# A change to a kernel

A Trainium2 kernel in raw Bass for eight cores. Each change is traced through the code before it is run; then its result is given, and at the end why.

## The inputs

From the reference program:

~~~python
kernel_name = 'mk_seq_postln_d1_jaxref_r4_e8eba2'
~~~

The reference program's inputs, by name, type and shape, before any split over the cores:

~~~text
L0_attn_x: float32 [1, 4096, 512]
L0_attn_Wq: float32 [512, 512]
L0_attn_Wk: float32 [512, 512]
L0_attn_Wv: float32 [512, 512]
L0_attn_Wg: float32 [512, 512]
L0_attn_Wp: float32 [512, 512]
L0_ffn_W_up: float32 [2048, 512]
L0_ffn_W_gate: float32 [2048, 512]
L0_ffn_W_down: float32 [512, 2048]
~~~

## The kernel

This version passes the check below. Parts that the changes do not touch are left out, as marked.

~~~python
from contextlib import ExitStack
import numpy as np
import concourse.bass as bass
import concourse.mybir as mybir
from concourse.alu_op_type import AluOpType as ALU
ACT = mybir.ActivationFunctionType
AX = mybir.AxisListType
F32 = mybir.dt.float32
F32R = mybir.dt.float32r
F16 = mybir.dt.float16
F8 = mybir.dt.float8e4
P = 128
CORES = 8
TOKENS, D, E = 4096, 512, 2048
KT = D // P
ET = E // P
OWN = TOKENS // CORES
TT = OWN // P
PREFIX = (TOKENS - OWN) // P
BLOCK_OF_CORE = (7, 5, 2, 0, 6, 4, 3, 1)
FIRST = 4
PAIRS = (PREFIX - FIRST) // 2
HALF = D // 2
X_SLOTS = 2
KV_SLOTS = 4
T_SLOTS = 4
PIECE = 1024
MATS = 3
PER_MAT = D * E // (P * PIECE)
PIECES = MATS * PER_MAT
RESIDENT = 4
SPARE = 4
WARM_UP = 9
TAIL = 10
WHOLE = 2
# ... lines 36 to 41 stand in the diff
ROW_SCALE = 64.0
H_SCALE = 8.0
RMS_EPS = float(np.finfo(np.float32).eps)
LN_EPS = 1e-5
NORM_FLOOR = 1e-30
QUANT_EPS = 1e-8
V_, K_ = range(2)
UP, GATE = range(2)
PARTS = ((0, 0), (0, 1), (1, 0))
EARLY = [("fv", t) for t in range(FIRST)] + [("fk", t) for t in range(FIRST)]
PLAIN = [(kind, c) for c in range(FIRST, FIRST + 2) for kind in ("pk", "pv")]
OWNED = [(kind, m) for kind in ("k", "v", "q", "g", "s") for m in range(4)]
FULL = EARLY + PLAIN + OWNED
def chunks_of(q):
    return FIRST + 2 * q, FIRST + 2 * q + 1
def quarters(q):
    a, b = chunks_of(q)
    return [("pk", a), ("pv", b), ("pv", a), ("pk", b)]
PAIRED = [use for q in range(1, PAIRS) for use in quarters(q)]
SPLIT = ([("fv", 0), ("fv", 1)] + EARLY[FIRST:] + [("fv", 2), ("fv", 3)] + PLAIN + PAIRED
         + [use for use in OWNED if use[0] != "g"])
ORDER_FULL = {use: n + 1 for n, use in enumerate(FULL)}
ORDER_SPLIT = {use: n + 1 for n, use in enumerate(SPLIT)}
BY_ROWS = [use for use in SPLIT if use[0] not in ("k", "q") and use not in PAIRED]
# ... lines 66 to 73 stand in the diff
K_A, V_B, V_A, K_B = range(4)
def product(q, name):
    return len(PRODUCTS) * (q - 1) + PRODUCTS.index(name) + 1
def quarter(q, which):
    return 4 * (q - 1) + which + 1
def added(q, which):
    return 3 * (q - 1) + (K_A, V_B, K_B).index(which) + 1
def snapshot(q, name):
    return 3 * (q - 1) + ("P1", "P6", "P5").index(name) + 1
def x_split(q):
    return 1 + 2 * q
def scaled(use):
    return use[0] in ("k", "q", "g")
def parts_of_chunk(c):
    kinds = ("fk", "fv") if c < FIRST else ("pk", "pv")
    return max(ORDER_SPLIT[kind, c] for kind in kinds)
STREAM = RESIDENT + SPARE
CODED_FROM = [STREAM + 1, STREAM + 2]
LOADS = ([(t, t) for t in range(8)] + [(16, STREAM)]
         + [(8, 0), (9, 1), (10, 2), (11, 3), (14, 0), (15, 1), (12, 4), (13, 5), (8, 4), (9, 5)]
         + [(t, STREAM) for t in range(2 * PER_MAT + 1, PIECES)]
         + [(t, STREAM + 1 + (t - 2 * PER_MAT) % 3) for t in range(2 * PER_MAT, PIECES)])
# ... lines 96 to 98 left out
LATE_CODES = [9] + list(range(2 * PER_MAT, PIECES))
SUM_ORDER = [t for q in range(PAIRS) for t in SUMS[q]]
# ... lines 101 to 107 left out
def first_load(t):
    return min(n for n, load in enumerate(LOADS) if load[0] == t)
def last_load(t):
    return max(n for n, load in enumerate(LOADS) if load[0] == t)
def earlier_in_slot(n):
    return [i for i in range(n) if LOADS[i][1] == LOADS[n][1]]
def freed_in(n):
    t = LOADS[n][0]
    uses = SUMS if last_load(t) != n else CODES
    return min((q for q in uses if t in uses[q]), default=PAIRS)
def loads_at(q):
    return [n for n in range(len(LOADS)) if earlier_in_slot(n) and freed_in(earlier_in_slot(n)[-1]) == q]
def build(nc, x_first, x_rows, x_pairs, x_own_t, x_own_rows, w_vk, w_late, w_ffn, out):
    ctx = ExitStack()
    def sem(name):
        return ctx.enter_context(nc.semaphore(name))
    def sb(name, shape, dt, where=ctx):
        return where.enter_context(nc.sbuf_tensor(name, shape, dt))
    def overlay(*lives):
        made = []
        for n, life in enumerate(lives):
            stack = ctx if n == len(lives) - 1 else ExitStack()
            made.append([sb(*buffer, stack) for buffer in life])
            if stack is not ctx:
                stack.close()
        return made
    causal = sb("causal", [P, P], F32)
    ident = sb("ident", [P, P], F32)
    ones = sb("ones", [P, P], F32)
# ... lines 137 to 149 stand in the diff
    scale = sb("scale", [P, MATS], F32)
    thr = sb("thr", [P, MATS], F32)
    nthr = sb("nthr", [P, MATS], F32)
    ffn_scale = sb("ffn_scale", [P, 6], F32)
    stats = sb("stats", [P, TT, 6], F32)
    ln = sb("ln", [P, TT, 2], F32)
    rstd = sb("rstd", [P, TT], F32)
    shift = sb("shift", [P, TT], F32)
    stats2 = sb("stats2", [P, TT + 1, 6], F32)
    ln2 = sb("ln2", [P, TT, 2], F32)
    rstd2 = sb("rstd2", [P, TT], F32)
    (raw_vk, raw_first), (_, stage_e), (codes,) = overlay(
        [("raw_vk", [P, KT, 2, D], F32), ("raw_first", [P, KT, FIRST * P], F32)],
# ... lines 163 to 190 left out
    (x_early,), (_, odd_raw), (x_odd, stage_s), (_, stage_c), (gateT, sT) = overlay(
        [("x_early", [P, 2, KT, FIRST * P], F32R)],
# ... lines 193 to 205 left out
    below = sb("below", [P, PIECE], F16)
    (magnitudes,), (rms_row,) = overlay([("magnitudes", [P, PIECE], F16)], [("rms_row", [P, OWN], F32)])
    state = [ctx.enter_context(nc.psum_tensor(f"state{t}", [P, D], F32)) for t in range(4)]
    work = [ctx.enter_context(nc.psum_tensor(f"work{t}", [P, D], F32)) for t in range(4)]
# ... lines 210 to 225 left out
        return stage_d[:] if s == STREAM + 3 else stage_c[:, s - STREAM - 1, :]
    def bank(use):
        kind, n = use
        if kind == "fk":
            return state[n]
        if kind == "fv":
            return work[n]
        if use in PLAIN:
            return work[PLAIN.index(use)]
        return work[(ORDER_OWN[use] + 3) % 4]
# ... lines 236 to 243 stand in the diff
        return OWN - P * use[1] if use[0] == "s" else D
    def parts_of(use, part):
        kind, n = use
        if kind == "k":
            return kT[:, part, n, :]
        if kind == "q":
            return qT[:, part, n, :]
        if kind == "v":
            return v_own[:, n, part, :]
        if kind == "s":
            return score_parts(n, part)
        return kv_parts[:, n % KV_SLOTS, kind in ("fv", "pv"), part, :]
    def score_parts(j, part):
        first = sum(OWN - P * i for i in range(j))
        return sT[:, part, first:first + OWN - P * j]
    warm_ready, ones_ready, consts_ready, fill_done = (sem(n) for n in ("warm_ready", "ones_ready", "consts_ready", "fill_done"))
    first_loaded = [sem(f"first_loaded{k}") for k in range(KT)]
    vk_loaded = [[sem(f"vk_loaded{k}_{n}") for n in range(2)] for k in range(KT)]
    x_loaded = [sem(f"x_loaded{s}") for s in range(X_SLOTS)]
# ... lines 263 to 269 stand in the diff
    late_loaded = [sem(f"late_loaded{s}") for s in range(LATE_SLOTS)]
# ... lines 271 to 278 stand in the diff
    xhi_ready, xlo_ready = sem("xhi_ready"), sem("xlo_ready")
    chunk_done, state_done = sem("chunk_done"), sem("state_done")
    abs_done, msum_ready, msum_all_ready, thr_ready = (sem(n) for n in ("abs_done", "msum_ready", "msum_all_ready", "thr_ready"))
    small, scales_ready = sem("small"), sem("scales_ready")
    below_ready, piece_coded = sem("below_ready"), sem("piece_coded")
    kvhi_ready, kvlo_ready = sem("kvhi_ready"), sem("kvlo_ready")
    o_done, gated, oghi_ready, oglo_ready = (sem(n) for n in ("o_done", "gated", "oghi_ready", "oglo_ready"))
    wp_done, u_ready, stats_ready, mean_ready, var_ready, rstd_ready, shift_ready, y_ready, last_var_ready, last_y_ready = (
        sem(n) for n in ("wp_done", "u_ready", "stats_ready", "mean_ready", "var_ready", "rstd_ready", "shift_ready", "y_ready", "last_var_ready", "last_y_ready"))
    yT_done, yThi_ready, yTlo_ready = sem("yT_done"), sem("yThi_ready"), sem("yTlo_ready")
    y_copied, y_combined, y_thi_ready, y_tlo_ready, s_codes_ready = (
        sem(n) for n in ("y_copied", "y_combined", "y_thi_ready", "y_tlo_ready", "s_codes_ready"))
    ffn_done = {name: sem(f"ffn_done_{name}") for name in PRODUCTS}
    ffn_kept = {name: sem(f"ffn_kept_{name}") for name in ("P1", "P6", "P5")}
    up0_added, gate1_added, gate0_added, up0_silu, up1_silu = (
        sem(n) for n in ("up0_added", "gate1_added", "gate0_added", "up0_silu", "up1_silu"))
    up_done, gate_done, down_done = sem("up_done"), sem("gate_done"), sem("down_done")
    silu_ready, h_ready, hhi_ready, hlo_ready = (sem(n) for n in ("silu_ready", "h_ready", "hhi_ready", "hlo_ready"))
    z_ready, stats2_ready, mean2_ready, centred, var2_ready, rstd2_ready = (
        sem(n) for n in ("z_ready", "stats2_ready", "mean2_ready", "centred", "var2_ready", "rstd2_ready"))
# ... lines 299 to 307 stand in the diff
    def wait_rows(engine, n):
        engine.wait_ge(rows_loaded[n % X_SLOTS], 16 * (n // X_SLOTS + 1))
    def wait_x(engine, q):
        engine.wait_ge(x_loaded[q % X_SLOTS], 16 * (q // X_SLOTS + 1))
    def wait_piece(engine, n):
        engine.wait_ge(piece_loaded[LOADS[n][1]], 16 * (len(earlier_in_slot(n)) + 1))
    def wait_late(engine, n):
        engine.wait_ge(late_loaded[n % LATE_SLOTS], 16 * (n // LATE_SLOTS + 1))
    block = ctx.enter_context(nc.Block())
    @block.sync
    def _(sp):
# ... lines 319 to 326 left out
        def load_piece(n):
            t, slot = LOADS[n]
            if earlier_in_slot(n):
# ... lines 330 to 333 left out
                else:
                    sp.wait_ge(abs_done, summed(old))
# ... lines 336 to 364 left out
        for q in range(PAIRS):
            if 0 < q and q + 3 < PAIRS:
                load_rows(q + 5)
            if 0 < q and q + 2 < PAIRS:
                load_x(q + 2)
            if q == PAIRS - 2:
                sp.wait_ge(xlo_ready, 2 * (PAIRS - 1))
                sp.dma_start(rows_own[:], x_own_rows).then_inc(rows_own_loaded, 16)
                sp.wait_ge(ssq_ready, PREFIX)
# ... lines 374 to 379 left out
        sp.wait_ge(product_done, product(PAIRS - 1, "P4"))
        sp.wait_ge(abs_done, PIECES)
        for n in range(2):
            load_piece(first_late_code + n)
        sp.wait_ge(quarter_added, added(PAIRS - 1, K_B))
# ... lines 385 to 387 left out
        for n in loads_at(PAIRS):
# ... lines 389 to 393 left out
            sp.dma_start(out[tt], y32[:, tt, :]).then_inc(out_stored, 16)
        sp.wait_ge(out_ready, TT)
        sp.dma_start(out[TT - 1][:, LAST_PARTS[0]], y32[:, TT - 1, LAST_PARTS[0]]).then_inc(out_stored, 16)
        sp.wait_ge(out_stored, 16 * TT)
        sp.wait_ge(last_stored, 16)
    @block.tensor
    def _(pe):
        def passes(dst, lhs, rhs, start, stop):
            for n, (a, b) in enumerate(PARTS):
                mm = pe.matmul(dst, lhs(a), rhs(b), start=start and n == 0, stop=stop and n == 2, skip_group_check=True)
# ... lines 404 to 419 stand in the diff
                    mm = pe.matmul(bank((kind, t))[:], x_early[:, a, k, t * P:(t + 1) * P], w_kv[:, n, b, k, :],
                                   start=k == 0 and (a, b) == PARTS[0], stop=k == KT - 1 and (a, b) == PARTS[-1], skip_group_check=True)
                if k == KT - 1 and parts[-1] == PARTS[-1]:
                    mm.then_inc(bank_full, 1)
        def project(kind, n, c):
            pe.wait_ge(bank_read, ORDER_ROWS["fv", PLAIN.index((kind, c))])
            for k in range(KT):
                tile = k if c == FIRST else KT + (k + 2) % KT
                block, first = tile // 2, tile % 2 * P
                mm = passes(bank((kind, c))[:], lambda a: x_even[:, a, block, first:first + P],
                            lambda b: w_kv[:, n, b, k, :], k == 0, k == KT - 1)
            mm.then_inc(bank_full, 1)
        def multiply(q, dst, block, other, start=True):
            for k in range(2):
                mm = passes(dst[:], lambda a: x_parts(q)[:, a, block, k * P:(k + 1) * P], lambda b: other(b, k), start and k == 0, k == 1)
            mm.then_inc(product_done, 1)
        def k_rows(first):
            return lambda b, k: w_kv[:, K_, b, first + k, :]
        def v_rows(first):
# ... lines 439 to 457 stand in the diff
            pe.wait_ge(lo_ready, parts_of_chunk(c))
            for t in tiles:
                mm = passes(state[t][:], lambda a: kv_parts[:, c % KV_SLOTS, 0, a, t * P:(t + 1) * P],
                            lambda b: kv_parts[:, c % KV_SLOTS, 1, b, :], c == 0, c == PREFIX - 1)
                if c == PREFIX - 1:
                    mm.then_inc(state_done, 1)
                elif t == KT - 1:
                    mm.then_inc(chunk_done, 1)
        def pair(q):
            last_a, last_b = chunks_of(q - 1)
            pe.wait_ge(xlo_ready, x_split(q) - 1)
            pe.wait_ge(x_scaled, q)
            multiply(q, bank_y(q), A11, k_rows(0))
            if q == 1:
                pe.wait_ge(bank_read, ORDER_ROWS["pk", FIRST])
# ... lines 473 to 480 stand in the diff
            pe.wait_ge(tlo_ready, 2)
            multiply(q, bank_y(q), S2, of_t(T2), start=False)
            if q == 1:
                pe.wait_ge(bank_read, ORDER_ROWS["pk", FIRST + 1])
                pe.wait_ge(tlo_ready, 3)
            else:
                pe.wait_ge(quarter_added, added(q - 1, K_B))
            multiply(q, bank_z, S3, of_t(T3))
            add_to_state(last_b, range(1))
            pe.wait_ge(snapshot_taken, snapshot(q, "P6"))
            multiply(q, bank_y(q), S1, of_t(T1), start=False)
            add_to_state(last_b, range(1, KT))
            pe.wait_ge(snapshot_taken, snapshot(q, "P5"))
            multiply(q, bank_y(q), S4, v_rows(2), start=False)
# ... lines 495 to 498 left out
        def own_transposed(kind, weight, m, needed=None):
            free_bank((kind, m))
            for k in range(KT):
                if needed is not None and m == 0:
                    pe.wait_ge(latelo_ready, needed + k // 2 + 1)
                mm = passes(bank((kind, m))[:], lambda a: weight[:, a, k, m * P:(m + 1) * P], lambda b: x_own[:, b, k, :],
                            k == 0, k == KT - 1)
            mm.then_inc(bank_full, 1)
        def own_v(t):
            free_bank(("v", t))
            for k in range(KT):
                mm = passes(bank(("v", t))[:], lambda a: x_own[:, a, k, t * P:(t + 1) * P], lambda b: w_kv[:, V_, b, k, :],
                            k == 0, k == KT - 1)
            mm.then_inc(bank_full, 1)
        def scores(j):
            free_bank(("s", j))
            for m in range(KT):
                if j == 0:
                    pe.wait_ge(lo_ready, ORDER_SPLIT["q", m])
                mm = passes(bank(("s", j))[:, 0:OWN - P * j], lambda a: kT[:, a, m, j * P:(j + 1) * P],
                            lambda b: qT[:, b, m, j * P:OWN], m == 0, m == KT - 1)
            mm.then_inc(bank_full, 1)
# ... lines 521 to 523 left out
        def own_values(m):
            for j in range(TT):
                if m == 0:
                    pe.wait_ge(lo_ready, ORDER_SPLIT["s", j])
                mm = passes(state[m][:, j * P:OWN], lambda a: v_own[:, j, a, m * P:(m + 1) * P],
                            lambda b: score_parts(j, b), False, j == TT - 1)
            mm.then_inc(o_done, 1)
        pe.wait_ge(ones_ready, 1)
        for _ in range(WARM_UP):
            pe.matmul(state[0][:, 0:P], ones[:], ones[:], start=True, stop=True, skip_group_check=True)
# ... lines 534 to 538 left out
            pe.wait_ge(wlo_ready, 2 * k + 1)
            early("fv", V_, k, PARTS[1:])
            pe.wait_ge(whi_ready, 2 * k + 2)
            early("fk", K_, k, PARTS[:1])
            pe.wait_ge(wlo_ready, 2 * k + 2)
            early("fk", K_, k, PARTS[1:])
        a, b = chunks_of(0)
        pe.wait_ge(xlo_ready, x_split(0))
        project("pk", K_, a)
        project("pv", V_, a)
# ... lines 549 to 566 stand in the diff
        own_transposed("k", w_kv[:, K_], 1)
        add_to_state(PREFIX - 1)
        for m in range(2, KT):
            own_transposed("k", w_kv[:, K_], m)
        for t in range(TT):
            own_v(t)
        for m in range(KT):
            own_transposed("q", w_q, m, WQ)
        for m in range(KT):
            own_transposed("g", w_g, m, WG)
# ... lines 577 to 582 left out
        def project_out(tt, k):
            mm = passes(work[tt][:], lambda a: ogT[:, a, k, tt * P:(tt + 1) * P], lambda b: w_out[:, b, k, :],
                        k == 0, k == KT - 1)
            if k == KT - 1:
                mm.then_inc(wp_done, 1)
        def transpose_y(tt):
            pe.wait_ge(*((last_y_ready, 1) if tt == TT - 1 else (y_ready, tt + 1)))
            for k in range(KT):
                mm = pe.transpose(work[tt][:, k * P:(k + 1) * P], y32[:, tt, k * P:(k + 1) * P], ident[:])
            mm.then_inc(yT_done, 1)
# ... lines 593 to 609 left out
        def expand(t, which, first=0, last=TT - 1):
            dst, done = (state[t % 2], up_done) if which == UP else (state[2 + t % 2], gate_done)
            cols = slice(first * P, (last + 1) * P)
            for k in range(KT):
                for part in range(2):
                    mm = pe.matmul(dst[:, cols], codes[:, which * ET + t, k * P:(k + 1) * P], yT[:, part, k, cols],
                                   start=part == 0 and k == 0, stop=part == 1 and k == KT - 1, skip_group_check=True)
            if last == TT - 1:
                mm.then_inc(done, 1)
        def contract(t, dst, tt, cols=slice(0, D)):
            for part in range(2):
                mm = pe.matmul(dst, hT[:, part, t, tt * P:(tt + 1) * P], codes[:, 2 * ET + t, cols],
                               start=t == 0 and part == 0, stop=t == ET - 1 and part == 1, skip_group_check=True)
            if t == ET - 1:
                mm.then_inc(down_done, 1)
# ... lines 625 to 641 left out
        def ffn_multiply(s, name, dst, block, other, start=True):
            for n in range(2):
                for k in range(2):
                    for part in range(2):
                        first = n == 0 and k == 0 and part == 0
                        mm = pe.matmul(dst[:, n * HALF:(n + 1) * HALF], block(WHOLE + 2 * s + n, k), other(part, k),
                                       start=start and first, stop=k == 1 and part == 1, skip_group_check=True)
            mm.then_inc(ffn_done[name], 1)
# ... lines 650 to 653 left out
        def y_block(half, tokens):
            return lambda part, k: yT[:, part, 2 * half + k, tokens * HALF:(tokens + 1) * HALF]
# ... lines 656 to 740 left out
    def _(act):
# ... lines 742 to 747 left out
        def split_late(n):
            wait_late(act, n)
            ks = slice(2 * (n % 2), 2 * (n % 2) + 2)
# ... lines 751 to 753 left out
            elif n < WP:
                act.wait_ge(product_done, product(PAIRS - 1, "P4"))
# ... lines 756 to 760 left out
        def function_of(use):
            kind, n = use
            if kind == "g":
                wait_bank_read(act, use)
                act.activation(gateT[:, n, :], gateT[:, n, :], ACT.Tanh, scale=0.5).then_inc(function_done, 1)
                return
            e, cols = ORDER_SPLIT[use], columns(use)
            if scaled(use):
                wait_bank_read(act, use)
                act.activation(slot32(use), slot32(use), ACT.Silu).then_inc(function_done, 1)
                act.wait_ge(function_done, ORDER_COLUMNS[use])
            else:
                act.wait_ge(bank_full, ORDER_FULL[use])
                if e > T_SLOTS:
                    act.wait_ge(lo_ready, e - T_SLOTS)
                if kind == "s":
                    act.activation(slot32(use)[:, 0:cols], bank(use)[:, 0:cols], ACT.Copy).then_inc(bank_read, 1)
# ... lines 778 to 785 stand in the diff
            elif kind == "k":
                act.wait_ge(chunk_done, PREFIX - 2)
            elif kind == "v":
                act.wait_ge(state_done, KT)
            elif kind == "q":
                act.wait_ge(product_done, product(PAIRS - 1, "P4"))
            elif kind == "s":
                act.wait_ge(piece_coded, PIECES)
            act.activation(parts_of(use, 0), slot32(use)[:, 0:cols], ACT.Copy).then_inc(hi_ready, 1)
        def silu_of(q, which):
            use = quarters(q)[which]
            act.wait_ge(rest_ready, q)
            if which == V_A:
                act.wait_ge(product_done, product(q, "P3"))
                act.wait_ge(lo_ready, ORDER_SPLIT[use] - T_SLOTS)
                src = bank_y(q)[:]
            else:
                act.wait_ge(quarter_added, added(q, which))
                src = slot32(use)
            act.activation(slot32(use), src, ACT.Silu, scale=rest[:, use[1]:use[1] + 1]).then_inc(quarter_silu, 1)
        def high_of(q, which):
            use = quarters(q)[which]
            act.wait_ge(quarter_silu, quarter(q, which))
            act.wait_ge(chunk_done, use[1] - KV_SLOTS + 1)
            act.activation(parts_of(use, 0), slot32(use), ACT.Copy).then_inc(hi_ready, 1)
        def keep(q, name, dst):
# ... lines 812 to 814 left out
            elif name == "P6" and q > 1:
                act.wait_ge(quarter_added, added(q - 1, K_B))
            elif name == "P5":
                act.wait_ge(quarter_added, added(q, K_A))
            act.activation(dst[:], bank_y(q)[:], ACT.Copy).then_inc(snapshot_taken, 1)
        def square_x(q):
            for c in chunks_of(q):
# ... lines 822 to 827 left out
        def wait_x_parts(q):
            if q == 1:
                act.wait_ge(bank_full, len(EARLY))
            elif q == 2:
# ... lines 832 to 834 left out
        def split_x(q):
            act.wait_ge(x_scaled, q)
# ... lines 837 to 842 left out
        def sum_piece(t):
            wait_piece(act, first_load(t))
            act.wait_ge(abs_done, summed(t) - 1)
            if summed(t) == PIECES:
                act.wait_ge(ssq_own_ready, TT)
            act.activation(magnitudes[:], slot_of_piece(LOADS[first_load(t)][1]), ACT.Abs, accum_out=asum[:, t:t + 1]).then_inc(abs_done, 1)
        def square_own(t):
            act.wait_ge(rows_own_loaded, 16)
            act.wait_ge(abs_done, PIECES - 1)
            act.wait_ge(ssq_own_ready, t)
            act.activation(magnitudes[:, 0:D], rows_own[:, t, :], ACT.Square, accum_out=ssq_own[:, t:t + 1]).then_inc(ssq_own_ready, 1)
        act.wait_ge(warm_ready, 1)
        act.activation(warm[:], warm[:], ACT.Silu).then_inc(warm_ready, 1)
# ... lines 856 to 860 left out
        for use in SPLIT[:2]:
            function_of(use)
        square_x(0)
        for use in SPLIT[2:2 + FIRST]:
            function_of(use)
        square_x(1)
        for use in SPLIT[2 + FIRST:2 * FIRST]:
# ... lines 868 to 878 left out
        for q in range(1, PAIRS):
# ... lines 880 to 886 left out
            if q + 2 < PAIRS:
                square_x(q + 2)
            if q + 1 < PAIRS:
# ... lines 890 to 894 left out
            if q + 1 < PAIRS:
                split_combined(q + 1)
            else:
                for t in range(TT // 2, TT):
                    square_own(t)
                act.wait_ge(ssq_own_ready, TT)
# ... lines 901 to 908 left out
            if q == PAIRS - 1:
                split_late(XO + 1)
            silu_of(q, V_A)
            high_of(q, V_A)
        silu_of(PAIRS - 1, K_B)
        high_of(PAIRS - 1, K_B)
# ... lines 915 to 919 left out
        for n, use in enumerate(("v", t) for t in range(TT)):
# ... lines 921 to 938 left out
        def norm_y(tt):
            act.wait_ge(shift_ready, tt + 1)
            act.activation(y32[:, tt, :], u32[:, tt, :], ACT.Identity, scale=rstd[:, tt:tt + 1],
                           bias=shift[:, tt:tt + 1]).then_inc(y_ready, 1)
        def high_y(tt):
            act.wait_ge(yT_done, tt + 1)
            act.activation(yT[:, 0, :, tt * P:(tt + 1) * P], work[tt][:].rearrange("p (k t) -> p k t", k=KT), ACT.Copy,
                           scale=ROW_SCALE).then_inc(yThi_ready, 1)
# ... lines 947 to 949 left out
        def high_y_t(n):
            act.wait_ge(y_combined, 7 + n)
            act.activation(y_t[:, 0, 2 * n:2 * n + 2], y_t_raw[:, 2 * n:2 * n + 2], ACT.Copy, scale=ROW_SCALE).then_inc(y_thi_ready, 1)
# ... lines 953 to 961 left out
        def silu_whole(t):
# ... lines 963 to 965 left out
            act.activation(silu_u[:, t % 2, :], state[t % 2][:], ACT.Silu, scale=ffn_scale[:, 0:1]).then_inc(silu_ready, 1)
# ... lines 967 to 972 left out
        def ffn_keep(s, name):
# ... lines 974 to 978 left out
            elif name == "P6":
# ... lines 980 to 987 left out
        def silu_up0(s):
            act.wait_ge(up0_added, s + 1)
            u = u_pair[:, s % 2, :, 0:HALF]
            act.activation(u, u, ACT.Silu, scale=ffn_scale[:, 0:1]).then_inc(up0_silu, 1)
        def silu_up1(s):
# ... lines 993 to 995 left out
            act.activation(u_pair[:, s % 2, :, HALF:D], ffn_banks(s)[0][:].rearrange("p (n t) -> p n t", n=2), ACT.Silu,
                           scale=ffn_scale[:, 0:1]).then_inc(up1_silu, 1)
# ... lines 998 to 1021 left out
        act.activation(last, last, ACT.Copy, scale=rstd2[:, TT - 1:TT]).then_inc(last_half_ready, 1)
# ... lines 1023 to 1025 left out
    def _(dve):
# ... lines 1027 to 1034 left out
        def low_late(n):
            ks = slice(2 * (n % 2), 2 * (n % 2) + 2)
# ... lines 1037 to 1040 left out
        def scale_bank(use):
            kind, n = use
            dve.wait_ge(bank_full, ORDER_FULL[use])
            if kind != "g":
                dve.wait_ge(lo_ready, ORDER_SPLIT[use] - T_SLOTS)
            dve.tensor_tensor(gateT[:, n, :] if kind == "g" else slot32(use), bank(use)[:], rms_row[:],
                              ALU.mult).then_inc(bank_scaled, 1)
        def low_part(use):
            kind, n = use
            e, cols = ORDER_SPLIT[use], columns(use)
            if kind == "s":
                wait_bank_read(dve, use)
                diagonal = slot32(use)[:, 0:P]
                dve.tensor_tensor(diagonal, diagonal, causal[:], ALU.mult).then_inc(masked, 1)
            dve.wait_ge(hi_ready, e)
            dve.tensor_tensor(parts_of(use, 1), slot32(use)[:, 0:cols], parts_of(use, 0).bitcast(F32),
                              ALU.subtract).then_inc(lo_ready, 1)
        def low_plain():
            dve.wait_ge(xhi_ready, 1)
# ... lines 1060 to 1070 stand in the diff
            a11, a12, a22, a21 = (raw[:, n * HALF:(n + 1) * HALF] for n in range(4))
            s1, s2, s3, s4 = (combined_raw(q)[:, n - S1, :] for n in (S1, S2, S3, S4))
            if q == 1:
                dve.wait_ge(bank_full, len(EARLY))
            elif q == 2:
                dve.wait_ge(bank_full, len(EARLY) + len(PLAIN))
            else:
                dve.wait_ge(product_done, product(q - 2, "P4"))
            dve.wait_ge(x_scaled, q)
            dve.tensor_tensor(s1, a22, a21, ALU.add).then_inc(combined, 1)
# ... lines 1081 to 1094 left out
        def low_t(n):
            dve.wait_ge(traw_ready, 4)
            dve.wait_ge(thi_ready, n + 1)
            dve.tensor_tensor(w_t[:, 1, n], t_raw[:, n], w_t[:, 0, n].bitcast(F32), ALU.subtract).then_inc(tlo_ready, 1)
        def add_up(q, which):
# ... lines 1100 to 1104 left out
            dve.tensor_tensor(slot32(use), src[:], kept[:], ALU.add).then_inc(quarter_added, 1)
        def sum_of_mat(m):
            dve.wait_ge(abs_done, max(summed(t) for t in range(PER_MAT * m, PER_MAT * (m + 1))))
            dve.tensor_reduce(msum[:, m:m + 1], asum[:, PER_MAT * m:PER_MAT * (m + 1)], AX.X, ALU.add).then_inc(msum_ready, 1)
        def thresholds(m):
            col = slice(m, m + 1)
            dve.wait_ge(msum_all_ready, m + 1)
            dve.tensor_scalar(scale[:, col], msum_all[:, col], 1.0 / (D * E), QUANT_EPS, ALU.mult, ALU.add).then_inc(small, 1)
            dve.wait_ge(small, m + 1)
            dve.tensor_scalar(thr[:, col], scale[:, col], 0.5, None, ALU.mult).then_inc(thr_ready, 1)
            dve.tensor_scalar(nthr[:, col], scale[:, col], -0.5, None, ALU.mult).then_inc(thr_ready, 1)
# ... lines 1116 to 1126 left out
        def ffn_scales():
            dve.reciprocal(ffn_scale[:, 3:4], scale[:, 0:1]).then_inc(small, 1)
            dve.tensor_tensor(ffn_scale[:, 4:5], scale[:, 0:1], scale[:, 1:2], ALU.mult).then_inc(small, 1)
            dve.tensor_scalar(ffn_scale[:, 0:1], scale[:, 0:1], 1.0 / ROW_SCALE, None, ALU.mult).then_inc(scales_ready, 1)
            dve.wait_ge(small, MATS + 2)
            dve.tensor_scalar(ffn_scale[:, 1:2], ffn_scale[:, 3:4], 1.0 / (H_SCALE * ROW_SCALE), None, ALU.mult).then_inc(scales_ready, 1)
            dve.tensor_tensor(ffn_scale[:, 5:6], ffn_scale[:, 4:5], scale[:, 2:3], ALU.mult).then_inc(small, 1)
            dve.wait_ge(small, MATS + 3)
            dve.tensor_scalar(ffn_scale[:, 2:3], ffn_scale[:, 5:6], H_SCALE, None, ALU.mult).then_inc(scales_ready, 1)
        dve.memset(ones[:], 1.0).then_inc(ones_ready, 1)
# ... lines 1137 to 1142 stand in the diff
        for use in SPLIT[:2 * FIRST]:
# ... lines 1144 to 1149 stand in the diff
        combine_x(1)
        low_part(PLAIN[2])
        low_x(1)
        low_t(2)
# ... lines 1154 to 1159 stand in the diff
                low_part(quarters(q - 1)[V_A])
                low_part(quarters(q - 1)[K_B])
            add_up(q, K_A)
            if q + 1 < PAIRS:
                scale_x(q + 1)
                combine_x(q + 1)
            low_part(quarters(q)[K_A])
            if q + 1 < PAIRS:
                low_x(q + 1)
            for m in CODED_FROM:
# ... lines 1170 to 1172 left out
                code_piece(t)
            add_up(q, V_B)
            if q + 1 < PAIRS:
                low_combined(q + 1)
            if q == PAIRS - 1:
                low_late(XO)
                low_late(XO + 1)
            for t in CODES.get(q, [])[1:]:
                code_piece(t)
            low_part(quarters(q)[V_B])
# ... lines 1183 to 1195 stand in the diff
        scale_bank(("k", 1))
        low_part(("k", 0))
        code_piece(LATE_CODES[0])
        scale_bank(("k", 2))
        low_part(("k", 1))
        thresholds(2)
        scale_bank(("k", 3))
        low_part(("k", 2))
        low_part(("k", 3))
        code_piece(LATE_CODES[1])
# ... lines 1206 to 1271 left out
        def combine_y(half, first):
            cols = slice(half * P, (half + 1) * P)
            (b11, b12), (b21, b22) = ([y_columns[:, 2 * n:2 * n + 2, t * HALF + cols.start:t * HALF + cols.stop] for t in range(2)]
                                      for n in range(2))
            t1, t2, t3, t4 = (y_t_raw[:, n, :, cols] for n in range(4))
# ... lines 1277 to 1341 left out
        def low_pair(s):
            ts = slice(WHOLE + 2 * s, WHOLE + 2 * s + 2)
# ... lines 1344 to 1355 left out
        def add_ffn(n, src, tt, cols):
            z = y32[:, tt, cols]
# ... lines 1358 to 1362 left out
        def norm_out(tt, parts, cols):
# ... lines 1364 to 1367 left out
            if cols.stop < D:
                left = y32[:, tt, cols.stop:D]
                dve.tensor_scalar(left, left, ln2[:, tt, 0:1], None, ALU.subtract).then_inc(centred, 1)
            dve.wait_ge(rstd2_ready, tt + 1)
            dve.tensor_scalar(y32[:, tt, cols], y32[:, tt, cols], ln2[:, tt, 0:1], rstd2[:, tt:tt + 1], ALU.subtract,
                              ALU.mult).then_inc(out_ready, 1)
        for tt in range(TT - 1):
            add_ffn(tt, work[tt][:], tt, slice(0, D))
            norm_out(tt, 1, slice(0, D))
        for n, half in enumerate(LAST_PARTS):
# ... lines 1378 to 1380 left out
    def _(pool):
        pool.memset(causal[:], 1.0).then_inc(fill_done, 1)
        pool.memset(ident[:], 0.0).then_inc(fill_done, 1)
# ... lines 1384 to 1386 left out
        pool.affine_select(out=ident[:], in_=ident[:], compare_op=ALU.not_equal, fill=1.0, base=0, pattern=[[1, P]],
                           channel_multiplier=-1).then_inc(consts_ready, 1)
        pool.wait_ge(consts_ready, 4)
        def rms_of(first, last, done):
            cols = slice(first, last)
            pool.wait_ge(ssq_ready, last)
            pool.tensor_scalar(ssq[:, cols], ssq[:, cols], 1.0 / D, RMS_EPS, ALU.mult, ALU.add).then_inc(rms_eps_ready, 1)
            pool.wait_ge(rms_eps_ready, done)
            pool.tensor_tensor(rms[:, cols], ssq[:, cols], minus_half[:, 0:last - first], ALU.pow).then_inc(rms_ready, 1)
        def norms_of(q):
            first, last = FIRST + 2 * q, FIRST + 2 * q + 2
# ... lines 1398 to 1408 stand in the diff
            t1, t2, t3, t4 = (t_raw[:, n] for n in range(4))
            pool.tensor_tensor(t1, top[1], top[0], ALU.subtract).then_inc(traw_ready, 1)
            pool.tensor_tensor(t3, bottom[1], top[1], ALU.subtract).then_inc(traw_ready, 1)
            rms_of(FIRST, FIRST + 2, 2)
            pool.wait_ge(traw_ready, 1)
            pool.tensor_tensor(t2, bottom[1], t1, ALU.subtract).then_inc(traw_ready, 1)
            norms_of(1)
            pool.wait_ge(traw_ready, 3)
            pool.tensor_tensor(t4, bottom[0], t2, ALU.subtract).then_inc(traw_ready, 1)
# ... lines 1418 to 1428 stand in the diff
                    pool.partition_all_reduce(msum_all[:, m:m + 1], msum[:, m:m + 1], P, bass.bass_isa.ReduceOp.add).then_inc(msum_all_ready, 1)
# ... lines 1430 to 1436 stand in the diff
            ts = slice(WHOLE + 2 * s, WHOLE + 2 * s + 2)
            (a11, a12), (a21, a22) = ([codes[:, which * ET + ts.start:which * ET + ts.stop, half * HALF:(half + 1) * HALF] for half in range(2)]
                                      for which in (UP, GATE))
            s1, s2, s3, s4 = (s_codes[:, n, 2 * s:2 * s + 2, :] for n in range(4))
            pool.tensor_tensor(s1, a21, a22, ALU.add, saturate=False).then_inc(s_codes_ready, 1)
            pool.tensor_tensor(s3, a11, a21, ALU.subtract, saturate=False).then_inc(s_codes_ready, 1)
            pool.wait_ge(s_codes_ready, 4 * s + 1)
            pool.tensor_tensor(s2, s1, a11, ALU.subtract, saturate=False).then_inc(s_codes_ready, 1)
            pool.wait_ge(s_codes_ready, 4 * s + 3)
            pool.tensor_tensor(s4, a12, s2, ALU.subtract, saturate=False).then_inc(s_codes_ready, 1)
        pool.wait_ge(piece_coded, PIECES)
# ... lines 1448 to 1451 left out
        for tt in range(TT - 1):
# ... lines 1453 to 1455 left out
            pool.tensor_tensor(rstd[:, tt:tt + 1], ln[:, tt, 1:2], minus_half[:, 0:1], ALU.pow).then_inc(rstd_ready, 1)
# ... lines 1457 to 1459 left out
        pool.tensor_tensor(rstd[:, TT - 1:TT], ln[:, TT - 1, 1:2], minus_half[:, 0:1], ALU.pow).then_inc(rstd_ready, 1)
# ... lines 1461 to 1463 left out
        for tt in range(TT):
            pool.wait_ge(var2_ready, tt + 1)
            pool.tensor_tensor(rstd2[:, tt:tt + 1], ln2[:, tt, 1:2], minus_half[:, 0:1], ALU.pow).then_inc(rstd2_ready, 1)
    ctx.close()
def kernel(**inputs):
# ... lines 1469 to 1483 left out
    def x_of(block):
        own = x[block * OWN:(block + 1) * OWN]
        earlier = np.zeros((PREFIX * P, D), x.dtype)
        count = block * OWN
        earlier[slice(0, count) if block >= CORES // 2 else slice(PREFIX * P - count, PREFIX * P)] = x[:count]
        first, pairs = earlier[:FIRST * P], earlier[FIRST * P:].reshape(PAIRS, 2, P, KT, P).transpose(0, 4, 1, 3, 2)
        pairs = np.stack([pairs[:, :, 0], pairs[:, :, 1, [2, 3, 0, 1]]], 2)
        return {"x_first": np.ascontiguousarray(first.T.reshape(KT, P, FIRST * P)),
# ... lines 1492 to 1497 left out
    args = [nc.dram_tensor(n, a.shape, mybir.dt.from_np(a.dtype), kind="ExternalInput").ap() for n, a in in_maps[0].items()]
    out = nc.dram_tensor("out", (TT, P, D), F32, kind="ExternalOutput").ap()
# ... lines 1500 to 1503 left out
~~~

## The check

Each version is built for the chip and then run in the instruction-level simulator with its race detector on. The run must end, and the outputs must be finite and agree with the reference within bounds. A version can fail by a data race, a semaphore race, a deadlock, NaN or inf, wrong values, a read of memory that it has not written, or a refusal by the build. The simulator fills memory that was never written with NaN and refuses most reads of bytes that still belong to an earlier tile. The race detector takes semaphore waits and drains, with what follows from them, as order. Queue order serves between TensorE's matmuls and transposes, except in the row-tile case below; on another engine it does not order a compute instruction's write after an earlier compute instruction's read, whatever the distance. It also counts as data races, when nothing orders them, two engines on one PSUM bank and 32-partition quadrant, reads included; two matmuls from different row tiles of one tiling mode into one bank and quadrant; and two Pool instructions in which different Q7 cores both read or both write the same 16 partitions, the cores being counted from each operand's start partition. A wait on an engine's compute instruction covers its earlier compute instructions. Most reads of SBUF or PSUM bytes last written under another tensor's name are refused, padding included.

## Change 1, to the kernel above

~~~diff
--- before.py
+++ after.py
@@ -36,6 +36,8 @@
 FFN_PAIRS = (ET - WHOLE) // 2
 CONTRACT_IN = {3: 2, 4: 3, 5: 4, FFN_PAIRS: 5}
 LATE_SLOTS = 2
+BLOCK = 32
+BLOCKS = P // BLOCK
 XO, WQ, WG, WP = 0, 2, 4, 6
 LATE = 8
 LAST_PARTS = [slice(0, D - P), slice(D - P, D)]
@@ -66,8 +68,7 @@
 BY_COLUMNS = [use for use in OWNED if use[0] in ("k", "q", "g")]
 ORDER_ROWS = {use: n + 1 for n, use in enumerate(BY_ROWS)}
 ORDER_COLUMNS = {use: n + 1 for n, use in enumerate(BY_COLUMNS)}
-OWN_RING = [("n", 0)] + OWNED
-ORDER_OWN = {use: n for n, use in enumerate(OWN_RING)}
+ORDER_OWN = {use: n + 1 for n, use in enumerate(OWNED)}
 PRODUCTS = ("P1", "P2", "P6", "P7", "P5", "P3", "P4")
 A11, A12, A22, S1, S2, S3, S4 = range(7)
 T1, T2, T3, T4 = range(4)
@@ -137,13 +138,15 @@
     warm = sb("warm", [P, 1], F32)
     minus_half = sb("minus_half", [P, FIRST], F32)
     minus_one = sb("minus_one", [P, 2], F32)
-    norm = sb("norm", [P, PREFIX], F32R)
+    norm = sb("norm", [P, 2, 2, BLOCK], F32)
+    norm_rows = sb("norm_rows", [P, 2, 2, BLOCK], F32)
+    norm_spread = sb("norm_spread", [P, 2, P], F32)
     rest = sb("rest", [P, PREFIX], F32)
-    ident_r = sb("ident_r", [P, P], F32R)
     ssq = sb("ssq", [P, PREFIX], F32)
     rms = sb("rms", [P, PREFIX], F32)
     ssq_own = sb("ssq_own", [P, TT], F32)
-    rms_own = sb("rms_own", [P, TT], F32)
+    rms_own = sb("rms_own", [P, TT, BLOCK], F32)
+    rms_own_rows = sb("rms_own_rows", [P, TT, BLOCK], F32)
     asum = sb("asum", [P, PIECES], F32)
     msum = sb("msum", [P, MATS], F32)
     msum_all = sb("msum_all", [P, MATS], F32)
@@ -236,8 +239,6 @@
     bank_x, bank_z = work[0], work[2]
     def bank_y(q):
         return work[1] if q % 2 else work[3]
-    def norm_bank(q):
-        return bank_y(q)
     def slot32(use):
         return t32[:, (ORDER_SPLIT[use] - 1) % T_SLOTS, :]
     def columns(use):
@@ -263,7 +264,8 @@
     rows_loaded = [sem(f"rows_loaded{s}") for s in range(X_SLOTS)]
     piece_loaded = [sem(f"piece_loaded{s}") for s in range(STREAM + 4)]
     traw_ready, thi_ready, tlo_ready = sem("traw_ready"), sem("thi_ready"), sem("tlo_ready")
-    norm_ready, rest_ready, norms_spread, inverse_ready, ident_ready = (sem(n) for n in ("norm_ready", "rest_ready", "norms_spread", "inverse_ready", "ident_ready"))
+    norm_ready, rest_ready, norms_turned, norms_spread, inverse_ready = (
+        sem(n) for n in ("norm_ready", "rest_ready", "norms_turned", "norms_spread", "inverse_ready"))
     x_scaled, combined = sem("x_scaled"), sem("combined")
     product_done, snapshot_taken, quarter_added, quarter_silu = (
         sem(n) for n in ("product_done", "snapshot_taken", "quarter_added", "quarter_silu"))
@@ -271,8 +273,8 @@
     rows_own_loaded = sem("rows_own_loaded")
     firsthi_ready, firstlo_ready = sem("firsthi_ready"), sem("firstlo_ready")
     whi_ready, wlo_ready, latehi_ready, latelo_ready = (sem(n) for n in ("whi_ready", "wlo_ready", "latehi_ready", "latelo_ready"))
-    ssq_own_ready, ms_own_ready, rms_own_ready, row_spread, rms_row_ready = (
-        sem(n) for n in ("ssq_own_ready", "ms_own_ready", "rms_own_ready", "row_spread", "rms_row_ready"))
+    ssq_own_ready, ms_own_ready, rms_own_ready, rms_own_turned, rms_row_ready, blocks_cleared = (
+        sem(n) for n in ("ssq_own_ready", "ms_own_ready", "rms_own_ready", "rms_own_turned", "rms_row_ready", "blocks_cleared"))
     bank_full, bank_read, bank_scaled, function_done = (sem(n) for n in ("bank_full", "bank_read", "bank_scaled", "function_done"))
     masked, hi_ready, lo_ready = sem("masked"), sem("hi_ready"), sem("lo_ready")
     ssq_ready, rms_eps_ready, rms_ready = sem("ssq_ready"), sem("rms_eps_ready"), sem("rms_ready")
@@ -299,9 +301,7 @@
     out_ready, last_half_ready, out_stored = sem("out_ready"), sem("last_half_ready"), sem("out_stored")
     last_stored = sem("last_stored")
     def wait_bank_read(engine, use):
-        if use[0] == "n":
-            engine.wait_ge(rms_row_ready, 1)
-        elif scaled(use):
+        if scaled(use):
             engine.wait_ge(bank_scaled, ORDER_COLUMNS[use])
         else:
             engine.wait_ge(bank_read, ORDER_ROWS[use])
@@ -404,16 +404,16 @@
             return mm
         def free_bank(use):
             n = ORDER_OWN[use]
-            if n == 0:
-                pe.wait_ge(quarter_silu, quarter(PAIRS - 2, V_A))
-            elif n == 1:
+            if n == 1:
                 pe.wait_ge(quarter_added, added(PAIRS - 1, K_A))
             elif n == 2:
                 pe.wait_ge(quarter_silu, quarter(PAIRS - 1, V_A))
             elif n == 3:
                 pe.wait_ge(quarter_added, added(PAIRS - 1, K_B))
+            elif n == 4:
+                pe.wait_ge(quarter_silu, quarter(PAIRS - 2, V_A))
             else:
-                wait_bank_read(pe, OWN_RING[n - 4])
+                wait_bank_read(pe, OWNED[n - 5])
         def early(kind, n, k, parts):
             for t in range(FIRST):
                 for a, b in parts:
@@ -439,19 +439,6 @@
             return lambda b, k: w_kv[:, V_, b, first + k, :]
         def of_t(n):
             return lambda b, k: w_t[:, b, n, k, :]
-        def spread_norms(q):
-            pe.wait_ge(norm_ready, q)
-            pe.wait_ge(ident_ready, 1)
-            if q == 1:
-                pe.wait_ge(bank_read, ORDER_ROWS["pv", FIRST])
-            elif q == 2:
-                pe.wait_ge(bank_read, ORDER_ROWS["pv", FIRST + 1])
-            else:
-                pe.wait_ge(quarter_silu, quarter(q - 2, V_A))
-            for n, c in enumerate(chunks_of(q)):
-                mm = pe.matmul(norm_bank(q)[:, n * P:(n + 1) * P], norm[:, c:c + 1].broadcast_to((P, P)), ident_r[:], start=n == 0,
-                               stop=True, skip_group_check=True)
-            mm.then_inc(norms_spread, 1)
         def add_to_state(c, tiles=range(KT)):
             if c == 0:
                 pe.wait_ge(bank_read, max(ORDER_ROWS["fk", t] for t in range(FIRST)))
@@ -473,8 +460,6 @@
             else:
                 pe.wait_ge(quarter_added, added(q - 1, K_A))
             multiply(q, bank_x, A12, k_rows(2))
-            if q + 1 < PAIRS:
-                spread_norms(q + 1)
             add_to_state(last_a)
             pe.wait_ge(xlo_ready, x_split(q))
             pe.wait_ge(snapshot_taken, snapshot(q, "P1"))
@@ -549,18 +534,11 @@
         add_to_state(0)
         project("pk", K_, b)
         add_to_state(1)
-        spread_norms(1)
         project("pv", V_, b)
         add_to_state(2)
         add_to_state(3)
         for q in range(1, PAIRS):
             pair(q)
-        pe.wait_ge(rms_own_ready, 1)
-        free_bank(("n", 0))
-        for t in range(TT):
-            mm = pe.matmul(bank(("n", 0))[:, t * P:(t + 1) * P], rms_own[:, t:t + 1].broadcast_to((P, P)), ident[:], start=t == 0,
-                           stop=True, skip_group_check=True)
-        mm.then_inc(row_spread, 1)
         pe.wait_ge(latelo_ready, WQ)
         own_transposed("k", w_kv[:, K_], 0)
         add_to_state(PREFIX - 2)
@@ -778,8 +756,8 @@
                     act.wait_ge(masked, n + 1)
                 else:
                     act.wait_ge(*((rms_own_ready, 1) if kind == "v" else (rms_ready, 1 if n < FIRST else 2)))
-                    norms = rms_own if kind == "v" else rms
-                    act.activation(slot32(use), bank(use)[:], ACT.Silu, scale=norms[:, n:n + 1]).then_inc(bank_read, 1)
+                    norm_of = rms_own[:, n, 0:1] if kind == "v" else rms[:, n:n + 1]
+                    act.activation(slot32(use), bank(use)[:], ACT.Silu, scale=norm_of).then_inc(bank_read, 1)
                     act.wait_ge(bank_read, ORDER_ROWS[use])
             if kind in ("pk", "pv"):
                 act.wait_ge(chunk_done, n - KV_SLOTS + 1)
@@ -1060,11 +1038,16 @@
             hi = x_even[:, 0, 0:4, :].bitcast(F32)
             dve.tensor_tensor(x_even[:, 1, 0:4, :], x_raw[:, 0].rearrange("p c (b k) t -> p (c b) (k t)", b=2), hi,
                               ALU.subtract).then_inc(xlo_ready, 1)
+        def turn_norms(q):
+            dve.wait_ge(norm_ready, q)
+            if q > 2:
+                dve.wait_ge(norms_spread, BLOCKS * (q - 2))
+            dve.transpose(norm_rows[:, q % 2].rearrange("p c t -> p (c t)"), norm[:, q % 2].rearrange("p c t -> p (c t)")).then_inc(norms_turned, 1)
         def scale_x(q):
             wait_x(dve, q)
-            dve.wait_ge(norms_spread, q)
+            dve.wait_ge(norms_spread, BLOCKS * q)
             raw = x_raw[:, q % X_SLOTS]
-            norms = norm_bank(q)[:, 0:2 * P].rearrange("p (c t) -> p c t", c=2).unsqueeze(2).broadcast_to((P, 2, KT, P))
+            norms = norm_spread[:].unsqueeze(2).broadcast_to((P, 2, KT, P))
             dve.tensor_tensor(raw, raw, norms, ALU.mult).then_inc(x_scaled, 1)
         def combine_x(q):
             raw = x_raw[:, q % X_SLOTS].rearrange("p c k t -> p (c k t)")
@@ -1137,6 +1120,8 @@
         dve.memset(warm[:], 0.0).then_inc(warm_ready, 1)
         dve.memset(minus_half[:], -0.5).then_inc(consts_ready, 1)
         dve.memset(minus_one[:], -1.0).then_inc(consts_ready, 1)
+        dve.memset(norm[:], 0.0).then_inc(blocks_cleared, 1)
+        dve.memset(rms_own[:], 0.0).then_inc(blocks_cleared, 1)
         for k in range(KT):
             low_early(k)
         low_plain()
@@ -1144,6 +1129,7 @@
             low_part(use)
         low_part(PLAIN[0])
         low_part(PLAIN[1])
+        turn_norms(1)
         for n in range(2):
             low_t(n)
         scale_x(1)
@@ -1154,6 +1140,7 @@
         low_combined(1)
         low_part(PLAIN[3])
         low_t(3)
+        turn_norms(2)
         for q in range(1, PAIRS):
             if q > 1:
                 add_up(q - 1, K_B)
@@ -1183,13 +1170,14 @@
             for m in SUMMED_IN:
                 if SUMMED_IN[m] == q:
                     sum_of_mat(m)
+            if q + 2 < PAIRS:
+                turn_norms(q + 2)
+        dve.wait_ge(rms_own_ready, 1)
+        dve.transpose(rms_own_rows[:].rearrange("p c t -> p (c t)"), rms_own[:].rearrange("p c t -> p (c t)")).then_inc(rms_own_turned, 1)
         add_up(PAIRS - 1, K_B)
         low_part(quarters(PAIRS - 1)[V_A])
         low_part(quarters(PAIRS - 1)[K_B])
-        dve.wait_ge(abs_done, PIECES)
-        dve.wait_ge(row_spread, 1)
-        dve.tensor_copy(rms_row[:], bank(("n", 0))[:]).then_inc(rms_row_ready, 1)
-        dve.wait_ge(rms_row_ready, 1)
+        dve.wait_ge(rms_row_ready, BLOCKS)
         low_late(WQ)
         scale_bank(("k", 0))
         low_late(WQ + 1)
@@ -1398,11 +1386,23 @@
             cols = slice(first, last)
             rms_of(first, last, q + 2)
             pool.wait_ge(rms_ready, q + 2)
-            pool.tensor_scalar(norm[:, cols], rms[:, cols], NORM_FLOOR, None, ALU.max).then_inc(norm_ready, 1)
+            if q == 1:
+                pool.wait_ge(blocks_cleared, 2)
+            elif q > 2:
+                pool.wait_ge(norms_turned, q - 2)
+            pool.tensor_scalar(norm[:, q % 2, :, 0], rms[:, cols], NORM_FLOOR, None, ALU.max).then_inc(norm_ready, 1)
             pool.wait_ge(norm_ready, q)
-            pool.tensor_tensor(rest[:, cols], norm[:, cols].bitcast(F32), minus_one[:], ALU.pow).then_inc(inverse_ready, 1)
+            pool.tensor_tensor(rest[:, cols], norm[:, q % 2, :, 0], minus_one[:], ALU.pow).then_inc(inverse_ready, 1)
             pool.wait_ge(inverse_ready, q)
             pool.tensor_tensor(rest[:, cols], rest[:, cols], rms[:, cols], ALU.mult).then_inc(rest_ready, 1)
+        def spread_norms(q):
+            pool.wait_ge(norms_turned, q)
+            if q > 1:
+                pool.wait_ge(x_scaled, q - 1)
+            for n in range(BLOCKS):
+                tokens = slice(n * BLOCK, (n + 1) * BLOCK)
+                pool.partition_broadcast(norm_spread[:, :, tokens], norm_rows[n * BLOCK:n * BLOCK + 1, q % 2], P).then_inc(norms_spread, 1)
+                pool.wait_ge(norms_spread, BLOCKS * (q - 1) + n + 1)
         def combine_weights():
             top, bottom = ([raw_vk[:, 2 * n:2 * n + 2, which, :] for which in (K_, V_)] for n in range(2))
             pool.wait_ge(wlo_ready, 2 * KT)
@@ -1418,11 +1418,15 @@
             pool.wait_ge(traw_ready, 4)
             for n in range(4):
                 pool.tensor_copy(w_t[:, 0, n], t_raw[:, n]).then_inc(thi_ready, 1)
-        pool.tensor_copy(ident_r[:], ident[:]).then_inc(ident_ready, 1)
+                if n == 1:
+                    pool.wait_ge(thi_ready, 2)
+                    spread_norms(1)
         rms_of(0, FIRST, 1)
         combine_weights()
         for q in range(2, PAIRS):
             norms_of(q)
+            pool.wait_ge(rest_ready, q)
+            spread_norms(q)
             for m in SUMMED_IN:
                 if SUMMED_IN[m] + 2 == q:
                     pool.wait_ge(msum_ready, m + 1)
@@ -1430,7 +1434,13 @@
         pool.wait_ge(ssq_own_ready, TT)
         pool.tensor_scalar(ssq_own[:], ssq_own[:], 1.0 / D, RMS_EPS, ALU.mult, ALU.add).then_inc(ms_own_ready, 1)
         pool.wait_ge(ms_own_ready, 1)
-        pool.tensor_tensor(rms_own[:], ssq_own[:], minus_half[:], ALU.pow).then_inc(rms_own_ready, 1)
+        pool.tensor_tensor(rms_own[:, :, 0], ssq_own[:], minus_half[:], ALU.pow).then_inc(rms_own_ready, 1)
+        pool.wait_ge(rms_own_turned, 1)
+        pool.wait_ge(abs_done, PIECES)
+        for n in range(BLOCKS):
+            pool.partition_broadcast(rms_row[:].rearrange("p (c t) -> p c t", c=TT)[:, :, n * BLOCK:(n + 1) * BLOCK],
+                                     rms_own_rows[n * BLOCK:n * BLOCK + 1], P).then_inc(rms_row_ready, 1)
+            pool.wait_ge(rms_row_ready, n + 1)
         pool.wait_ge(msum_ready, MATS)
         pool.partition_all_reduce(msum_all[:, MATS - 1:MATS], msum[:, MATS - 1:MATS], P, bass.bass_isa.ReduceOp.add).then_inc(msum_all_ready, 1)
         def combine_codes(s):
~~~

### Trace

**Step 1, hunks in order.**
- Constants: BLOCK = 32, BLOCKS = 4.
- `ORDER_OWN` is now numbered from OWNED with +1; `OWN_RING` goes.
- Buffers: `norm` becomes [P,2,2,32] F32. `norm_rows`, `norm_spread` and `rms_own_rows` are new, `rms_own` becomes [P,4,32], and `ident_r` goes.
- `norm_bank` goes.
- Semaphores: `norms_turned`, `rms_own_turned` and `blocks_cleared` come; `ident_ready` and `row_spread` go.
- `wait_bank_read` and `free_bank` lose the "n" case; n == 4 gets the V_A wait.
- PE: `spread_norms` and the own-row spread go, with their waits.
- ACT: the scale becomes `rms_own[:, n, 0:1]`.
- DVE: `turn_norms` is new, `scale_x` reads `norm_spread`, there are two memsets, the own transpose is new, and the wait is now `rms_row_ready` ≥ 4.
- Pool: the norm write is strided, and `partition_broadcast` runs in `spread_norms` and for `rms_row`.

**Step 2, bank numbering.** Old ("n",0) was 0 and ("k",0) was 1; now ("k",0) is again 1. `work[(ORDER_OWN[use] + 3) % 4]` gives work[0], [1], [2], [3] for n = 1 to 4. Work[3] is `bank_y(10)`, and n == 4 waits `quarter_silu` for V_A of pair 10, its last reader. For n = 5, `OWNED[n - 5]` is ("k",0), the earlier user of work[0]. The numbers agree.

**Step 3, are `bank_y` writes still guarded?** The removed PE `spread_norms(q)` held the waits on `quarter_silu(q-2, V_A)` and on `bank_read` of pv. P1 of pair q now writes `bank_y(q)` after only `xlo_ready` and `x_scaled >= q`. Does `x_scaled` carry the order?
- q = 1: work[1] was read by ACT for PLAIN[1] = ("pv",4). DVE runs `low_part(PLAIN[1])`, which waits `hi_ready`, before `scale_x(1)`. ACT gave that increment after its `bank_read` wait.
- q = 2: work[3] belongs to PLAIN[3]. `low_part(PLAIN[3])` stands before the loop, and `scale_x(2)` is in iteration 1.
- q = 7: `scale_x(7)` is in iteration 6, after `low_part(quarters(5)[V_A])`. Its `hi_ready` follows ACT's `quarter_silu` wait for pair 5.
- q = 11: iteration 10 likewise covers V_A of pair 9.

DVE's own earlier bank reads are covered by `x_scaled` as well. The order is intact through DVE.

**Step 4, `norm` contents and hazards.** DVE memsets `norm` and `rms_own`; Pool waits `blocks_cleared >= 2` at q = 1, before its first write, and that covers both slots and `rms_own`. Pool writes `norm[:, q % 2, :, 0]`, [P,2], from `rms[:, cols]`, also [P,2]. At q = 3, slot 1 was read by turn 1 and by Pool's own pow: `norms_turned >= 1` closes the first and the earlier `inverse_ready` wait closes the second. At q = 11 the wait is `norms_turned >= 9`. DVE reads after `norm_ready >= q`.

**Step 5, `norm_rows`.** `turn_norms(3)` waits `norms_spread >= 4`, meaning all four broadcasts of pair 1. `turn_norms(11)` waits 36, which is pair 9. Turn 2 writes fresh slot 0. Pool reads after `norms_turned >= q`.

**Step 6, `norm_spread`.** It has a single buffer. Pool rewrites it for q = 2 after `x_scaled >= 1`, and for q = 11 after `x_scaled >= 10`. DVE reads it after `norms_spread >= 4q`. Every 32-token stretch is written: n = 0..3 covers columns 0 to 127 for both chunks.

**Step 7, values.** A DVE transpose turns each 32×32 block on its own, as the Trainium skill's VectorE page states. Thus `norm_rows[32n, c*32 + j] = norm[32n + j, c, 0]`. The row sliced is [1,2,32], and the target `norm_spread[:, :, tokens]` is [128,2,32]. Token 32n + j of chunk c lands at its own column. With `unsqueeze(2)` the shape is [P,2,KT,P], that of x_raw's slot. Both inputs start at partition 0. For the own rows, `rms_row` column c·128 + 32n + j gets token 32n + j of tile c, which is right.

**Step 8, Q7 cores.** The GPSIMD page of the Trainium skill says successive Pool instructions do not synchronise the cores. A broadcast reading partition 32n, counted from its start, uses core 0. Could it overlap another Pool instruction? Before `spread_norms(1)` stands `pool.wait_ge(thi_ready, 2)`; before later ones, `rest_ready >= q`. Each broadcast is followed by a wait on its own count, `4*(q-1)+n+1`. In the tail, `rms_own_turned` follows from `rms_own_ready`, and each broadcast waits for `n + 1`. No pair is left open.

**Step 9, deadlock at the start.** Pool: `norms_of(1)`, thi 1 and 2, then waits `norms_turned >= 1`. DVE: `turn_norms(1)` needs only `norm_ready`, and comes before `low_t(0)`. `low_t(0..1)` need thi 2, given already; `scale_x(1)` needs four broadcasts; `low_t(2)` needs thi 3, given after them. There is no cycle. `turn_norms(2)` needs `norms_of(2)`, which needs ACT's squares of pair 2. Their line is in 868-878, left out.

**Step 10, middle and last trips.** At the end of iteration 5 DVE runs `turn_norms(7)`, which needs `norm_ready` 7. Pool reaches it after `spread_norms(6)`: `norms_turned` 6 comes from the end of iteration 4 and `x_scaled` 5 from iteration 4. The squares of pair 7 are in ACT's iteration 5, before `split_combined(6)`, with rows loaded by SP's iteration 4. Pool's `msum_ready` wait for q is met in DVE's iteration q-2, where `sum_of_mat` precedes the turn. The last turn, 11, is in iteration 9, and `scale_x(11)` is in iteration 10.

**Step 11, the own tail.** ACT squares own tiles in iteration 11 before V_A. Pool writes `rms_own[:, :, 0]`, [P,4], and DVE waits `rms_own_ready` after its loop, then transposes. Pool waits `abs_done >= PIECES` before writing `rms_row`, which lies over `magnitudes`, so ACT's last use there is over. DVE reads `rms_row` after four increments. ACT's scale read of `rms_own[:, n, 0:1]` waits `rms_own_ready`. Pool's following `msum_ready` wait needs nothing later than DVE's loop, and `thresholds(2)` is later still.

**Step 12, what leaned on `ident_ready`?** PE still reads `ident` in `transpose_y`. It waits `y_ready` or `last_y_ready`; `y_ready` comes after `shift_ready`, then `rstd_ready` from Pool, which waited `consts_ready >= 4` first. Parts of that chain are left out, but both rstd writes are Pool's.

**Step 13, space and legality.** SBUF grows by 400 + 512 + 1024 - 512 + 496 + 512 = 2432 bytes per partition; the total cannot be formed. Semaphores grow by one. All new Pool operands are in SBUF. The Trainium skill does not say whether `partition_broadcast` takes a source starting at partition 32n or a stepped output.

**Step 14, weighing.** No fault was found. The riskiest new access is P1 writing `bank_y(q)` without its old wait; `low_part(quarters(q - 1)[V_A])` standing before `scale_x(q + 1)` closes it. What remains is the builder's view of `partition_broadcast` and SBUF space. The forecast is that the version should pass.

Verdict before the run: it passes the check (chance of passing: 80 in 100).

### Result

The version passed the check.

## Why change 1 passed

A near version failed with a data race:

~~~text
RaceCondition: Serialization hazard (Pool instruction with Q7 core 2 reading SBUF partitions 32-47 then Pool instruction with Q7 core 0 reading SBUF partitions 32-47): the earlier instruction is Pool instruction #24 and engine Pool is only synchronized with Pool instructions through #22 when the current instruction issues; two Q7 cores both reading, or both writing, the same 16 SBUF partitions at the same time can corrupt data and hang the Pool engine (seen on trn2 hardware). Make the Pool engine wait for the earlier instruction's completion before it issues the current one.
Earlier instruction:
[cut]
~~~

From that version to this one:

~~~diff
--- before.py
+++ after.py
@@ -1403,4 +1403,5 @@
                 tokens = slice(n * BLOCK, (n + 1) * BLOCK)
                 pool.partition_broadcast(norm_spread[:, :, tokens], norm_rows[n * BLOCK:n * BLOCK + 1, q % 2], P).then_inc(norms_spread, 1)
+                pool.wait_ge(norms_spread, BLOCKS * (q - 1) + n + 1)
         def combine_weights():
             top, bottom = ([raw_vk[:, 2 * n:2 * n + 2, which, :] for which in (K_, V_)] for n in range(2))
@@ -1419,4 +1420,5 @@
                 pool.tensor_copy(w_t[:, 0, n], t_raw[:, n]).then_inc(thi_ready, 1)
                 if n == 1:
+                    pool.wait_ge(thi_ready, 2)
                     spread_norms(1)
         rms_of(0, FIRST, 1)
@@ -1424,4 +1426,5 @@
         for q in range(2, PAIRS):
             norms_of(q)
+            pool.wait_ge(rest_ready, q)
             spread_norms(q)
             for m in SUMMED_IN:
@@ -1438,4 +1441,5 @@
             pool.partition_broadcast(rms_row[:].rearrange("p (c t) -> p c t", c=TT)[:, :, n * BLOCK:(n + 1) * BLOCK],
                                      rms_own_rows[n * BLOCK:n * BLOCK + 1], P).then_inc(rms_row_ready, 1)
+            pool.wait_ge(rms_row_ready, n + 1)
         pool.wait_ge(msum_ready, MATS)
         pool.partition_all_reduce(msum_all[:, MATS - 1:MATS], msum[:, MATS - 1:MATS], P, bass.bass_isa.ReduceOp.add).then_inc(msum_all_ready, 1)
~~~

The place most likely to break is Pool beside itself. `partition_broadcast(norm_spread[:, :, tokens], norm_rows[n * BLOCK:n * BLOCK + 1, q % 2], P)` reads from partition 32n. The message counts Q7 cores from the operand's start, so at n = 1 core 0 reads partitions 32-47, while in a full-height instruction core 2 reads them. The GPSIMD page supplies the base: consecutive Pool instructions are no barrier between cores. The two-reader rule itself comes from the check and the message.

The near version had no `pool.wait_ge(thi_ready, 2)`. Its last wait on an earlier Pool result was `traw_ready` 4, and two `tensor_copy` calls followed. That fits "synchronized … through #22" with #24 the second copy, so the pair is likely that copy and the n = 1 broadcast; the message does not name it. The added wait covers both copies. `pool.wait_ge(norms_spread, BLOCKS * (q - 1) + n + 1)` guards the reverse order, before the remaining copies, and `pool.wait_ge(rest_ready, q)` guards the product in `norms_of(q)`. The fourth added wait, `pool.wait_ge(rms_row_ready, n + 1)`, stands between the own-row broadcasts and the `partition_all_reduce` behind them. No run removed any of the four alone (not run).

The PSUM risk closes too: P1 of pair q waits `x_scaled >= q`, and DVE reaches `scale_x(q)` only after `low_part` of the V_A quarter of pair q-2, or of the matching plain use.

The trace in hindsight. The forecast was right. Step 8 decided it: it asked about a broadcast whose core 0 reads from partition 32n and named the `thi_ready`, `rest_ready` and per-broadcast waits, the first of which answers the near version's message. Step 3 closed the bank reuse. The counts hold: 12 pairs, `norms_spread` 36 for pair 9, 2432 bytes, one more semaphore.

Step 9 left the squares of pair 2 to an omitted span, and step 10's row-load iteration rests on an index mapping that is not printed. Step 11 covers the own squares only in part, since the first half's calls are left out. The result settles space and the builder's acceptance of `partition_broadcast` from partition 32n; behaviour on a chip was not run.

To carry over. When a Pool instruction whose operand starts above partition 0 is placed among full-height Pool instructions, count the Q7 cores from each operand's start and look for a completion wait both before and after it.
